# A change to a kernel

A Trainium2 kernel in raw Bass. Each change is traced through the code before it is run; then its result is given, and at the end why.

## The inputs

From the reference program:

~~~python
kernel_name = 'mk_gnn_preln_d2_gnn_r8_9d28d5'
~~~

The reference program's inputs, by name, type and shape:

~~~text
x: float32 [3125, 512]
src: int32 [50000]
dst: int32 [50000]
L0_gnn_Wq: float32 [512, 512]
L0_gnn_bq: float32 [512]
L0_gnn_Wk: float32 [512, 512]
L0_gnn_bk: float32 [512]
L0_gnn_Wo: float32 [512, 512]
L0_gnn_bo: float32 [512]
L1_gnn_W1: float32 [512, 512]
L1_gnn_b1: float32 [512]
L1_gnn_W2: float32 [512, 512]
L1_gnn_b2: float32 [512]
~~~

## The kernel

This version passes the check below. Parts that the changes do not touch are left out, as marked.

~~~python
def build(nc, io):
    import concourse.bass as bass
    from concourse import mybir
    from contextlib import ExitStack
    F32, F32R, BF16, F16, I32 = mybir.dt.float32, mybir.dt.float32r, mybir.dt.bfloat16, mybir.dt.float16, mybir.dt.int32
    ALU, ACT, AX = mybir.AluOpType, mybir.ActivationFunctionType, mybir.AxisListType
    N, D = io["x"].shape
    E = io["src"].shape[0]
    H = 8
    DH = D // H
    WIN = 125
    NW = N // WIN
# ... lines 13 to 15 left out
    CT = 17
# ... lines 17 to 35 left out
    with ctx:
# ... lines 37 to 48 left out
            arena = under_rows.enter_context(nc.sbuf_tensor("arena", [128, 2 * CT * D], F32))
# ... lines 50 to 166 left out
        turn = [wide[2][:, i * 512:(i + 1) * 512] for i in range(2)]
        sums = ctx.enter_context(nc.psum_tensor("sums", [128, 1024], F32))
        halves = sums[0:WIN, :].rearrange("p (u c) -> p u c", u=2)[:, :, 0:HD + HH]
        denp, accp = [halves[:, :, 0:HH], halves[:, :, HD:HD + HH]], [halves[:, :, HH:HH + HD], halves[:, :, 0:HD]]
        tiny = sums[:, 512 + HD + HH:1024]
        ends_T = turn[0][0:H, 0:256].rearrange("p (k n) -> p k n", k=2)
        carry = turn[0][:, 256:256 + 2 * H].rearrange("p (k h) -> p k h", k=2)
        whole_turn = turn[1][0:H, 0:256].rearrange("p (k n) -> p k n", k=2)
        alphap = turn[1][0:WIN, 256:256 + H]
        aggp = sums[0:WIN, 0:D]
        degp = turn[1][0:WIN, KC * WIN:KC * WIN + 1]
        copied = [wide[k][:, D:2 * D] for k in range(2)]
        late_iota = sums[:, 512:512 + WIN]
        totp = tiny[:, 0:2 * NW].rearrange("p (j w) -> p j w", j=2)
        table_rows = sums[0:1, 0:2 * len(KEPT) * GTAB]
        assert 2 * len(KEPT) * GTAB <= 512
        turned_keys = [sums[:, 0:COLS], sums[:, COLS:2 * COLS]]
        bias_parts = sem("bias_parts")
        XG = 5
        XT = NW // XG
        COUNTED = 5
        NORMS = [(0, 1), (1, 2), (2, XG)]
        ROOTS_AT, NORM_AT = {1: 1, 6: 2}, {3: 1, 8: 2}
        ROW_SPLIT = [(0, 112), (112, WIN)]
        x_in, w_in, bias_in, ends_in = [sem(f"x_in{n}") for n in range(XG)], sem("w_in"), sem("bias_in"), sem("ends_in")
        part_ready, rest_ready, attn_second = sem("part_ready"), sem("rest_ready"), sem("attn_second")
        consts = sem("consts")
        pool_step = sem("pool_step")
        step = sem("step")
        endf_ready, side_done, tot_ready, tot_free = sem("endf_ready"), sem("side_done"), sem("tot_ready"), sem("tot_free")
        sort_ready = sem("sort_ready")
        key_step = [sem("key_step0"), sem("key_step1")]
        keys_turned = [sem("keys_turned0"), sem("keys_turned1")]
        sorted_keys = [sem("sorted_keys0"), sem("sorted_keys1")]
        stored_keys = [sem("stored_keys0"), sem("stored_keys1")]
        sorted_nodes, stored_nodes = sem("sorted_nodes"), sem("stored_nodes")
        tabs_done = sem("tabs_done")
        var_ready, std_ready, norm_ready = sem("var_ready"), sem("std_ready"), sem("norm_ready")
        def node_sems(p, *more):
            return {n: sem(f"{p}_{n}") for n in ("turn_ready", "col_ready", "sum_ready", "out_ready", "out_free", "step", *more)}
        s1, s3, s5 = node_sems("qk", "turn_free", "row_ready", "k_ready"), node_sems("wo", "turn_free", "sum_free", "q_step"), node_sems("fin", "row_free", "sum_free")
        store1 = [sem("store1_0"), sem("store1_1")]
        STORE1 = 2 * 16 * len(ROW_SPLIT)
        GROUPS = [(0, 2), (2, 6), (8, 8), (16, 9)]
        ROW_PARTS = [(0, 112), (112, WIN)]
        assert GROUPS[2][0] <= NW - 2 and GROUPS[-1][0] + GROUPS[-1][1] == NW
        attn_in, ATTN_FROM = [part_ready, attn_second, rest_ready, bias_parts], [NW, 0, NW, 4]
        store4 = [sem("store4_0"), sem("store4_1")]
        h2_rstd, h2_shift, table_in = (sem(n) for n in ("h2_rstd", "h2_shift", "table_in"))
        load5 = [sem("load5_0"), sem("load5_1")]
        store5 = sem("store5")
        TABLES_AT = (NW - 6, 0)
        TURN_AT = {(NW - 5, 1): 0, (NW - 4, 1): 1, (NW - 2, 0): 2, (NW - 1, 1): 3}
        KEY_TURNS = [(238, 1), (251, 0), (271, 0), (286, 0)]
        PARTS = [(0, 3), (3, 4), (7, 5), (12, CT - 12)]
        head_made, tail_made = sem("head_made"), sem("tail_made")
        PART = [max(n for n, (t0, k) in enumerate(PARTS) if t0 <= t) for t in range(CT)]
        def chunk_sems(p):
            s = {n: sem(f"{p}_{n}") for n in ("idx_ready", "decode", "oh_ready", "step",
                                              "acc_ready", "out_free")}
            if p == "ag":
                s["pk_free"], s["acc_free"] = sem("ag_pk_free"), sem("ag_acc_free")
            ready = "den_ready" if p == "at" else "out_ready"
            s[ready] = sem(f"{p}_{ready}")
            s["pk_in"] = [sem(f"{p}_pk_in{b}") for b in range(2)]
            s["rows_in"] = [[sem(f"{p}_rows_in{b}_{n}") for n in range(len(PARTS))] for b in range(2)]
            s["rows_free"] = [sem(f"{p}_rows_free{n}") for n in range(len(PARTS))]
            last = "store" if p == "at" else "kept"
            s[last] = sem(f"{p}_{last}")
            return s
        at, ag = chunk_sems("at"), chunk_sems("ag")
        list_in = [sem("list_in0"), sem("list_in1")]
        q_in = [sem("q_in0"), sem("q_in1")]
        q_free = sem("q_free")
        hot_tail_ready = sem("hot_tail_ready")
        first_hot = sem("first_hot")
        ohT_ready, wide_free, q_ready = sem("ohT_ready"), sem("wide_free"), sem("q_ready")
        rows_scaled, merge_step, acc_scaled, tail_ready, act_tail_ready = (sem(n) for n in ("rows_scaled", "merge_step", "acc_scaled", "tail_ready", "act_tail_ready"))
        act_msg_ready, msg_ready, exp_ready, msgs_free = (sem(n) for n in ("act_msg_ready", "msg_ready", "exp_ready", "msgs_free"))
        flag_step, whole_turned, whole_kept = (sem(n) for n in ("flag_step", "whole_turned", "whole_kept"))
# ... lines 247 to 253 stand in the diff
        HOT_TAIL, SCALE_AT = 6, 13
        BO_AT = 6
        SEG = [0, 2, 1, 1, 1, 1, 1, 1, 6]
        MID_SEG = 1
        EARLY = 11
        assert len(SEG) == len(Q_GROUPS) and MT <= EARLY <= sum(SEG) and sum(SEG) + MID_SEG <= CT
        STEPS, FLAG_STEPS = 2 * len(Q_GROUPS) + 9, 5
        SEG_STEP, PASSED_STEP, RES_STEP, LINKED_STEP = STEPS - 7, STEPS - 4, STEPS - 1, FLAG_STEPS - 1
        passed = {n: sem(f"{n}_passed") for n in ("sp", "pool", "dve", "pe")}
        def hold(eng, name, signal, value):
            eng.wait_ge(signal, value)
            eng.sem_inc(passed[name], 1)
        def pairs(eng, n, body):
            for t in range(n):
                body(t, t % 2, t // 2)
        def ahead(eng, n, depth, first, body):
            for d in range(depth):
                first(d, d % 2, d // 2)
            def both(t, b, i):
                first(t + depth, (b + depth) % 2, i + (b + depth) // 2)
                body(t, b, i)
            pairs(eng, n - depth, both)
            for t in range(n - depth, n):
                body(t, t % 2, t // 2)
        def given(eng, condition, body):
            if condition is True:
                body()
            elif condition is not False:
                with eng.If(condition):
                    body()
        def within(g, count):
            return True if isinstance(g, int) and g < NW else g < count
        def rounds(eng, bound, pair):
            for i in range(SURE + 1):
                pair(i)
            with eng.If(bound > 2 * SURE + 2):
                with eng.Fori(0, GMAX // 2 - SURE - 1) as k:
                    pair(k + (SURE + 1))
        def chunks(eng, count, body):
            def pair(i):
                for b in range(2):
                    given(eng, within(i * 2 + b, count), lambda: body(i * 2 + b, b, i))
            rounds(eng, count, pair)
        def pipeline(eng, count, full, tail):
            def pair(i):
                for b in range(2):
                    g = i * 2 + b
                    sure = within(g, count)
                    given(eng, sure, lambda: full(g, b, i))
                    if sure is not True:
                        with eng.If(g == count):
                            tail(g, b, i)
            rounds(eng, count + 1, pair)
        def chunk_count(eng, j):
            return eng.value_load(chunk_i[0:1, j, 2, LAG:LAG + 1], min_val=NW, max_val=GMAX - 1)
        def chunk_count_after(eng, j):
            eng.wait_ge(sort_ready, j + 1)
            return chunk_count(eng, j)
        block = ctx.enter_context(nc.Block())
        @block.sync
        def _(sp):
            for k, n in enumerate(("bq", "bk")):
                sp.dma_start(bias[k][0:BR, :], io[n].partition_broadcast(BR)).then_inc(bias_in, 16)
            for b in range(2):
                sp.dma_start(ends[:, b, :], io["src" if b == 0 else "dst"].rearrange("(p i) -> p i", i=EI)).then_inc(ends_in, 16)
            def load_x_group(n):
                tab = io["x"].rearrange("(t p) d -> p t d", p=WIN)[:, n * XT:(n + 1) * XT, :]
                for p0, p1 in ROW_SPLIT:
                    sp.dma_start(x_sb[p0:p1, n * XT:(n + 1) * XT, :], tab[p0:p1, :, :]).then_inc(x_in[n], 16)
            load_x_group(0)
            for k, n in enumerate(("Wq", "Wk")):
                sp.dma_start(w_sb[:, k, :, :], io[n].rearrange("(c p) d -> p c d", p=128)).then_inc(w_in, 16)
            for n in range(1, XG):
                load_x_group(n)
            def stored_qk(t):
                hold(sp, "sp", store1[t % 2], (t // 2 + 1) * STORE1)
                sp.sem_inc(s1["out_free"], 1)
            def store_qk(t, b, i):
                hold(sp, "sp", s1["out_ready"], t + 1)
                for p0, p1 in ROW_SPLIT:
# ... lines 334 to 447 left out
        def _(gp):
# ... lines 449 to 468 left out
            def gather(s, tab, into, g, b, first=0, end=CT):
                if first == 0:
                    hold(gp, "pool", s["idx_ready"], g + 1)
                for t in range(first, end):
                    if t == PARTS[PART[t]][0]:
# ... lines 474 to 546 left out
        def _(act):
# ... lines 548 to 638 left out
            def one(g, b, i):
                weights(g, b)
                act.wait_ge(msgs_free, g + 1)
                messages(g, b, MT, 8, act_msg_ready)
                act.wait_ge(whole_turned, g + 1)
                act.activation(whole_T, whole_turn, ACT.Copy).then_inc(whole_kept, 1)
                act.wait_ge(act_msg_ready, g * (CT - MT) + 7 - MT)
                act.sem_inc(at["rows_free"][1], 1)
                messages(g, b, 8, EARLY, act_msg_ready)
                act.wait_ge(at["acc_ready"], g + 1)
                messages(g, b, EARLY, 13, act_msg_ready)
                act.wait_ge(act_msg_ready, g * (CT - MT) + 12 - MT)
                act.sem_inc(at["rows_free"][2], 1)
                turned_fade(g, b)
                messages(g, b, 13, CT, act_msg_ready)
                act.wait_ge(act_msg_ready, (g + 1) * (CT - MT))
# ... lines 655 to 680 left out
            def make_heads(n, g, b, i):
                t0, k, part = HEADED[n]
                act.wait_ge(ag["rows_in"][b][part], (i + 1) * PARTS[part][1] * 16)
# ... lines 684 to 700 left out
        def _(pe):
# ... lines 702 to 714 left out
            for n in range(len(PARTS)):
# ... lines 716 to 784 left out
            def add_messages(g, b, t, tail=False):
# ... lines 786 to 791 left out
                elif t >= MT:
                    pe.wait_ge(act_msg_ready, g * (CT - MT) + t - MT + 1)
# ... lines 794 to 873 left out
            def agg(g, b, i):
# ... lines 875 to 877 left out
                for n, (t0, k) in enumerate(PARTS):
# ... lines 879 to 886 left out
                    last.then_inc(ag["acc_ready"] if n == len(PARTS) - 1 else ag["rows_free"][n], 1)
# ... lines 888 to 891 left out
                pe.sem_inc(ag["rows_free"][len(PARTS) - 1], 1)
# ... lines 893 to 900 left out
        def _(dve):
# ... lines 902 to 1140 left out
            def flags(g, b, scanned=lambda: None):
                st = Steps(flag_step, g, FLAG_STEPS)
                here = loc[:, b, 1:CT + 1]
                st.mark(dve.tensor_tensor(same[:, b, :], loc[:, b, 1:CT + 2], loc[:, b, 0:CT + 1], ALU.is_equal))
                st.mark(dve.tensor_tensor(sides_pen[:, b, :, :], here.unsqueeze(1).to_broadcast([128, 2, CT]),
                                          here[:, ::CT - 1].unsqueeze(2).to_broadcast([128, 2, CT]), ALU.is_equal))
                st.seen(2)
                st.then(dve.tensor_tensor(sides_pen[:, b, :, :], sides_pen[:, b, :, :], same[:, b, ::CT].unsqueeze(2).to_broadcast([128, 2, CT]), ALU.mult))
                st.then(dve.tensor_scalar(linked[:, b, :], linked[:, b, :], 1.0, BIG, ALU.subtract, ALU.mult))
                assert st.n == LINKED_STEP
                scanned()
                st.then(dve.tensor_copy(pen[:, 0:SEGS].rearrange("p (h t) -> p h t", h=H)[:, :, 1:CT], same[:, b, 1:CT].unsqueeze(1).to_broadcast([128, H, CT - 1])))
                st.end()
            dve.wait_ge(consts, 2 + 8 + 1)
            firsts = [(res[:, :, :], 0.0), (kept_sums[0][:, :], 0.0), (fade[:, :], 0.0), (others[:, :, :], 0.0),
                      (scratch[:, 0:4 * SEGS], -BIG), (from_left[:, :, :], -BIG), (from_right, -BIG)]
            for b in range(2):
                dve.wait_ge(store1[b], STORE1 * ((NW + 1 - b) // 2))
            for v, value in firsts:
                dve.memset(v, value).then_inc(step, 1)
            steps[0] += len(firsts)
            dve.wait_ge(step, steps[0])
            dve.sem_inc(at["step"], STEPS)
            dve.sem_inc(others_ready, 1)
            dve.sem_inc(merge_step, MERGE)
            dve.sem_inc(alpha_ready, 1)
            dve.sem_inc(acc_scaled, 1)
            dve.sem_inc(at["oh_ready"], 1)
            count = chunk_count(dve, 0)
            decode(at, 0, 0, 0, 5, 4)
            flags(0, 0)
            def messages(g, b, groups, ready):
                dve.wait_ge(exp_ready, g + 1)
                for t0, k in groups:
                    for u in range(2):
                        weights = den_in[1 - b][:, t0:t0 + k, u, :].unsqueeze(3).to_broadcast([128, k, HH, DH])
                        out, k_rows = (v.rearrange("p t (h d) -> p t h d", h=HH) for v in (msgs[:, t0:t0 + k, u, :], rows[:, 1 - b, t0:t0 + k, u * HD:(u + 1) * HD]))
                        last = dve.tensor_tensor(out, k_rows, weights, ALU.mult)
                    last.then_inc(ready, 1)
            def in_halves(v):
                return v.rearrange("p (u c) -> p u c", u=2)
            def merge(r, b):
                st = Steps(merge_step, r, MERGE)
                dve.wait_ge(alpha_ready, r + 1)
                dve.wait_ge(acc_scaled, r + 1)
                st.then(dve.tensor_tensor(kept_den[b], kept_den[1 - b], alpha[:, b, :], ALU.mult))
                dve.wait_ge(at["acc_ready"], r + 1)
                st.mark(dve.tensor_tensor(in_halves(kept_den[b]), in_halves(kept_den[b]), denp[b], ALU.add))
                st.mark(dve.tensor_tensor(in_halves(kept_sums[b][:, 0:D]), in_halves(kept_sums[b][:, 0:D]), accp[b], ALU.add))
                st.end()
            def merge_former(g, b, i):
                if b == 0:
                    given(dve, i > 0, lambda: merge(g, 0))
                else:
                    merge(g, 1)
            def attend(g, b, i):
                st = Steps(at["step"], g + 1, STEPS)
                node_hot(g, b)
                seam = isinstance(g, int) and g == 0
                if seam:
                    row_ids(at, 1 - b, i + b, 5)
                else:
                    dve.wait_ge(at["oh_ready"], g + 1)
                    decode(at, g + 1, 1 - b, i + b, 5, 4)
                merge_former(g, b, i)
                dve.wait_ge(msgs_free, g + 1)
                messages(g, b, [(0, MT)], msg_ready)
                made, summed = [], []
                for n in range(len(Q_GROUPS) + 1):
                    if n < len(Q_GROUPS):
                        t0, k = Q_GROUPS[n]
                        dve.wait_ge(q_ready, g * len(Q_GROUPS) + n + 1)
                        for part, (first, tiles) in enumerate(PARTS):
                            if t0 <= first < t0 + k:
                                dve.wait_ge(at["rows_in"][b][part], (i + 1) * tiles * 16)
                        if n >= 3:
                            st.seen(summed[n - 3])
                        made.append(st.mark(dve.tensor_tensor(prod[:, n % 3, 0:k * D], wide[n % 2][:, 0:k * D],
                                                              rows[:, b, t0:t0 + k, :].rearrange("p t d -> p (t d)"), ALU.mult)))
                    if seam and n == SEAM_DECODE:
# ... lines 1221 to 1226 stand in the diff
                        st.seen(made[n - 1])
                        dve.sem_inc(wide_free, 1)
                        summed.append(st.mark(dve.tensor_reduce(sc[:, :, t0:t0 + k].rearrange("p h t -> p t h"),
                                                                prod[:, (n - 1) % 3, 0:k * D].rearrange("p (t h d) -> p t h d", t=k, h=H), AX.X, ALU.add)))
                st.seen(summed[-1])
                def line(v):
                    return v.rearrange("p h t -> p (h t)")
                st.then(dve.tensor_tensor_scan(line(seg_max), pen[:, 0:SEGS], line(sc), -BIG, ALU.add, ALU.max))
                seg_made = st.mark(dve.tensor_tensor_scan(line(over)[:, ::-1], pen[:, 1:SEGS + 1][:, ::-1], line(seg_max)[:, ::-1], -BIG, ALU.add, ALU.max))
                assert seg_made == SEG_STEP
                flags(g + 1, 1 - b, lambda: st.seen(seg_made))
                st.mark(dve.tensor_copy(from_left[:, b, 0:1], from_left[:, 1 - b, 128:129]))
                dve.wait_ge(whole_kept, g + 1)
                dve.wait_ge(ends_turned, g + 1)
                st.mark(dve.tensor_tensor_scan(from_left[:, b, 1:129], whole_T[:, 0, :], ends_T[:, 0, :], from_left[:, 1 - b, 128:129], ALU.add, ALU.max))
                st.mark(dve.tensor_tensor_scan(from_right[:, 0:128][:, ::-1], whole_T[:, 1, :][:, ::-1], ends_T[:, 1, :][:, ::-1], -BIG, ALU.add, ALU.max))
                assert st.n == PASSED_STEP
                dve.wait_ge(first_hot, g + 1)
                dve.scalar_tensor_tensor(others[0:1, b, :], oh[0:1, b, 0, :], 1.0, first_chunk[0:1, b, :].to_broadcast([1, WIN]),
                                         ALU.subtract, ALU.mult).then_inc(others_ready, 1)
                hot_tail(b)
                dve.wait_ge(carry_turned, g + 1)
                st.then(dve.tensor_tensor(carried, carry.unsqueeze(3).to_broadcast([128, 2, H, CT]),
                                          sides_pen[:, b, :, :].unsqueeze(2).to_broadcast([128, 2, H, CT]), ALU.add))
                st.then(dve.tensor_reduce(top, reached, AX.X, ALU.max))
                res_made = st.mark(dve.tensor_tensor(res[:, :, :], sc[:, :, :], top, ALU.subtract))
                assert res_made == RES_STEP
                dve.wait_ge(faded_ready, g + 1)
                st.mark(dve.tensor_tensor(fade[:, :], carried[0:1, 0, :, 0], top[0:1, :, 0], ALU.subtract))
                st.end()
            def hot_tail(b):
                t0, k = CT - HOT_TAIL, HOT_TAIL
                dve.tensor_tensor(oh[:, b, t0:CT, :], iota[:, 0:WIN].unsqueeze(1).to_broadcast([128, k, WIN]),
                                  loc[:, b, t0 + 1:CT + 1].unsqueeze(2).to_broadcast([128, k, WIN]), ALU.is_equal).then_inc(hot_tail_ready, 1)
            def attend_last(g, b, i):
                merge_former(g, b, i)
                dve.wait_ge(at["acc_ready"], g + 1)
                messages(g, b, [(t, 4) for t in range(0, TT, 4)], tail_ready)
                dve.wait_ge(at["oh_ready"], g + 1)
                for n in range(2):
                    decode(ag, n, n, 0)
                window_dens(0)
                merge(g + 1, 1 - b)
            def window_dens(n):
                t0, k = GROUPS[n]
                v = attn_rows[:, t0:t0 + k, D:D + H]
                dve.wait_ge(attn_in[n], ATTN_FROM[n] + 16 * len(ROW_PARTS))
                dve.tensor_scalar(v, v, 1e-30, None, ALU.max).then_inc(s1["step"], 1)
                dve.wait_ge(s1["step"], NW + n + 1)
                dve.reciprocal(v, v).then_inc(at["den_ready"], 1)
            pipeline(dve, count, attend, attend_last)
            count1 = chunk_count(dve, 1)
            def sum_hot(g, b):
                dve.wait_ge(ag["oh_ready"], g + 1)
                dve.tensor_reduce(oh_sum[:, b, :], late_oh[:, b, :, :].bitcast(F32).rearrange("p t n -> p n t"), AX.X, ALU.add).then_inc(ag["kept"], 1)
            window_dens(1)
            DENS_AT = {3: 2, 10: 3}
            dve.wait_ge(bias_in, 48)
            def with_bias(t, b):
                for n, (t0, k) in enumerate(GROUPS):
                    if t == t0:
                        dve.wait_ge(x_in[n], 2 * 16 * len(ROW_PARTS))
                xt = x_sb[:, t, :]
                dve.tensor_tensor(xt, xt, bo_rows[:, :], ALU.add).then_inc(s3["q_step"], 1)
            def wo_stats(t, b):
                xt = x_sb[:, t, :]
                dve.wait_ge(s3["q_step"], t + 1)
                dve.wait_ge(s3["sum_ready"], t + 1)
                dve.tensor_tensor(xt, wide[b][0:WIN, 0:D], xt, ALU.add).then_inc(s3["step"], 1)
                hold(dve, "dve", s3["step"], t * 4 + 1)
                dve.sem_inc(s3["sum_free"], 1)
                dve.bn_stats(stats[:, b, :], xt).then_inc(s3["step"], 1)
                hold(dve, "dve", s3["step"], t * 4 + 2)
                dve.bn_aggr(mv[:, b, :], stats[:, b, :]).then_inc(s3["step"], 1)
                dve.wait_ge(s3["step"], t * 4 + 3)
                dve.wait_ge(s3["out_free"], t + 1)
                dve.tensor_scalar(rstd[:, b:b + 1], mv[:, b, 1:2], EPS, None, ALU.add).then_inc(s3["step"], 1)
                dve.wait_ge(s3["step"], t * 4 + 4)
                dve.sem_inc(var_ready, 1)
            def wo_norm(t, b):
# ... lines 1307 to 1332 left out
            def agg(g, b, i):
                st = Steps(ag["step"], g, 5)
                keep = first_chunk[0:WIN, b, :]
                def next_ids():
                    dve.wait_ge(ag["rows_in"][b][len(PARTS) - 1], (i + 1) * PARTS[-1][1] * 16)
# ... lines 1338 to 1388 left out
~~~

## The check

Each version is built for the chip and then run in the instruction-level simulator with its race detector on. The run must end, and the outputs must be finite and agree with the reference within bounds. A version can fail by a data race, a semaphore race, a deadlock, NaN or inf, wrong values, a read of memory that it has not written, or a refusal by the build. The simulator fills memory that was never written with NaN and refuses most reads of bytes that still belong to an earlier tile.

## Change 1, to the kernel above

~~~diff
--- before.py
+++ after.py
@@ -247,7 +247,7 @@
         ends_turned, carry_turned = sem("ends_turned"), sem("carry_turned")
         faded_ready, others_ready, alpha_turned, alpha_ready = (sem(n) for n in ("faded_ready", "others_ready", "alpha_turned", "alpha_ready"))
         Q_GROUPS = [(t, min(2, CT - t)) for t in range(0, CT, 2)]
-        MT = 3
+        MT = 2
         MERGE = 3
         LEAD = 3
         TT, SEAM_DECODE = 12, 5
@@ -1221,6 +1221,7 @@
                         decode(at, g + 1, 1 - b, i + b, 5, 4, False)
                     if n == 1:
                         dve.wait_ge(msg_ready, g + 1)
+                        dve.wait_ge(act_msg_ready, g * (CT - MT) + PARTS[0][1] - MT)
                         dve.sem_inc(at["rows_free"][0], 1)
                     if n > 0:
                         t0, k = Q_GROUPS[n - 1]
~~~

### Trace

1. Hunk one sets `MT` from 3 to 2. It touches the DVE group `messages(g, b, [(0, MT)], msg_ready)`, the ACT range `messages(g, b, MT, 8, act_msg_ready)`, tile 2 of `msgs`, `rows[:, 1-b]` and `den_in[1-b]`, and every count built on `CT - MT`. Hunk two adds a DVE wait on `act_msg_ready` before the increment of `at["rows_free"][0]`.

2. Tile split. DVE now makes tiles 0 and 1, and ACT makes 2 to 7, then 8 to 10, 11 to 12 and 13 to 16. Together these are 17 tiles with no gap and no overlap. ACT makes 15 per chunk, and `CT - MT` = 17 - 2 = 15.

3. ACT's own counts. `PARTS` covers tiles 0-2, 3-6, 7-11 and 12-16. Freeing part 1 waits for `g*15 + 7 - 2`, which is 5 tiles (2 to 6). Part 2 waits for 10 tiles (2 to 11). Both end on the last tile of the part. The last wait is `(g+1)*15`.

4. PE count. `elif t >= MT` waits for `g*15 + t - 2 + 1`: tile 2 gives g*15+1, tile 16 gives g*15+15. Tile 2 moves from DVE's tiles to this branch. The branch before the `elif` is left out; the printed one covers the moved tile with the right value.

5. Does a gather overwrite tile 2 of part 0 while ACT reads it? Part 0 holds tiles 0, 1 and 2, and DVE releases it at `n == 1`. `msg_ready` covers only tiles 0 and 1 now. The added line waits for `g*15 + 3 - 2` = g*15+1, which is ACT's tile 2. At g=0 that is 1, at g=7 it is 106, and at the last full chunk count-1 it is 15*(count-1)+1. The release follows both waits on the same queue, so the gather is ordered after both readers.

6. Could something other than tile 2 meet that value? Chunk g-1 ends at g*15 exactly, and the next increment is tile 2 of chunk g. The Trainium skill describes ScalarE's queue as strict FIFO, and the increments ride on successive ACT message instructions, as PE's per-tile waits also assume. The printed tail on DVE uses `tail_ready`, and a separate `act_tail_ready` exists. No competing increment is visible, and no clear is printed.

7. Does the new DVE wait close a cycle? DVE reaches it after `exp_ready >= g+1`, `msgs_free >= g+1` and `q_ready` for groups 0 and 1. In `one`, ACT runs `weights`, waits for `msgs_free >= g+1`, then makes tile 2. That is before its waits on `whole_turned` and `acc_ready`. DVE has already seen the same `msgs_free`, so ACT's gate is open. `wide_free` for group 0 is incremented just after the new wait, but nothing printed between ACT's `weights` and tile 2 needs it. The bodies of ACT's `weights` and `messages` are left out; tiles from 3 upward already went through them.

8. PE side of a cycle: PE may stop for tile 2 until ACT makes it, and ACT's tile 2 needs no later PE signal. `SEG` 0, 2, 1 and so on sums to 14; the assert `MT <= EARLY <= sum(SEG) and sum(SEG) + MID_SEG <= CT` reads 2 <= 11 <= 14 and 15 <= 17, so it holds.

9. Is ACT's read of rows tile 2 ordered after its gather? DVE waits in the previous `attend` for `rows_in` parts at group starts covering 0, 3, 7 and 12, then produces `res` and `fade`, the inputs the exponentials follow from. Tile 2 has the same position as tile 3, which ACT already reads. For g=0 the fill of the opposite slot is in left-out lines and is not judged.

10. Is ACT's write to msgs tile 2 safe against PE reading the former chunk? `act.wait_ge(msgs_free, g + 1)` stands before it. In the tail, DVE rewrites tiles 0 to 11, including 2, after `acc_ready >= g+1`. That signals PE's finished accumulation, which had waited for ACT's tile 2.

11. Legality: `t0=0, k=2` keeps the DVE operand shapes `[128, 2, HH, DH]` within their buffers. The added wait is a register expression of the form used by PE and ACT. Its counter grows 15 per chunk, less than `at["step"]` with `STEPS` = 2*9+9 = 27. No buffer grows.

12. Weighing: the riskiest new access is ACT's read of `rows[:, 1-b, 2]` against the gather into part 0. It is closed by `dve.wait_ge(act_msg_ready, g * (CT - MT) + PARTS[0][1] - MT)`. No fault is found in the printed lines. What remains is a hidden use of `MT` or of the old split. The forecast is that the version passes.

Verdict before the run: it passes the check (chance of passing: 88 in 100).

### Result

The version passed the check.

## Why change 1 passed

A near version failed with a data race:

~~~text
RaceCondition: Single-core race (core 0)
WRITE(arena) without proper synchronization with prior op READ(arena) which is Activation instruction #192, but this WRITE is only synchronized with Activation instructions through #190. The current op is SDMA packets on SWDGE queue 0 (qPoolDynamic) engines 0,1,2,3,4,5,6,7,8,9,10,11,12,13,14,15 (#23 on engine 0).
Prior Instruction I-9852 : ACT Activation wait:S[msgs_free]>=1 out=[dt.float32@nodes_set+1060:[[12800, 128], [1, 64]]] in=[dt.float32@arena_set+9728:[[17408, 128], [1, 64]], 0, dt.float32@nodes_set+1316:[[12800, 128], [1, 1]], 0] func=ActivationFunctionType.Copy 
[cut]
~~~

From that version to this one:

~~~diff
--- before.py
+++ after.py
@@ -1222,4 +1222,5 @@
                     if n == 1:
                         dve.wait_ge(msg_ready, g + 1)
+                        dve.wait_ge(act_msg_ready, g * (CT - MT) + PARTS[0][1] - MT)
                         dve.sem_inc(at["rows_free"][0], 1)
                     if n > 0:
~~~

The most exposed place is `rows` tile 2, in part 0 of `PARTS` (tiles 0 to 2). With `MT = 2`, DVE reads only tiles 0 and 1 and `messages(g, b, MT, 8, act_msg_ready)` gives tile 2 to ACT, yet DVE still releases part 0 to the Pool gather.

The added `dve.wait_ge(act_msg_ready, g * (CT - MT) + PARTS[0][1] - MT)` waits for g*15 + 1, ACT's tile 2, before `dve.sem_inc(at["rows_free"][0], 1)`. The near version lacks only that wait. Its message names a queue 0 `qPoolDynamic` write of `arena` against ACT `#192`, with ACT known only through `#190`.

The read starts at `arena_set+9728` in a row of 17408 = 2 * 17 * 512 elements. 9728 = 8704 + 1024, so it is slot 1, tile 2. Its wait `S[msgs_free]>=1` fits `g = 0`, whose messages read slot `1 - b = 1`. The writer is likely the part 0 gather for the next chunk; its lines are left out.

The deciding rule comes from the code and the message: a release must follow every reader of the part. In the kernel before the change, `MT = 3` put all three tiles under `msg_ready`. The new wait closes no cycle, because ACT reaches tile 2 after `weights` and `msgs_free`, and DVE has already passed the same `msgs_free` value.

On a chip. No chip run of this version is shown, and a pass in the simulator leaves that open.

The trace in hindsight. The forecast was right. Step 5 decided it: the release of part 0 must also follow ACT's tile 2, at g*15 + 1. Steps 5 and 6 rest on one increment per tile inside ACT's `messages`, a body left out; step 7 rests on the unseen `weights`, and step 9 left the fill of the slot for g=0 unjudged. For the simulated run, the pass settles those doubts and the one over a hidden use of `MT`. The near run confirms that tile 2 of the opposite slot is the access that needed the line.

To carry over. When a change moves the boundary of work between two engines, map each moved tile to its buffer part and check that the release of that part waits for the tile's new reader with the recounted value.
